# A change to a kernel

A Trainium2 kernel in Tile for eight cores. Each change is traced through the code before it is run; then its result is given, and at the end why.

## The inputs

From the reference program:

~~~python
kernel_name = 'mk_seq_preln_d1_jaxref_r8_b6d8a0'
~~~

The reference program's inputs, by name, type and shape, before any split over the cores:

~~~text
L0_attn_x: bfloat16 [16, 512, 128]
L0_attn_wq: bfloat16 [128, 128]
L0_attn_wk: bfloat16 [128, 128]
L0_attn_wv: bfloat16 [128, 128]
L0_attn_wo: bfloat16 [128, 128]
L0_ffn_wqkv: bfloat16 [2, 128, 1536]
L0_ffn_q_scale: bfloat16 [2, 64]
L0_ffn_k_scale: bfloat16 [2, 64]
L0_ffn_wo: bfloat16 [2, 512, 128]
L0_ffn_ln_g: bfloat16 [2, 128]
L0_ffn_ln_b: bfloat16 [2, 128]
L0_ffn_w1: bfloat16 [2, 128, 682]
L0_ffn_b1: bfloat16 [2, 682]
L0_ffn_w2: bfloat16 [2, 341, 128]
L0_ffn_b2: bfloat16 [2, 128]
~~~

## The kernel

This version passes the check below. Parts that the changes do not touch are left out, as marked.

~~~python
import math
from contextlib import ExitStack
import numpy as np
import ml_dtypes
import concourse.tile as tile
from concourse import bass, mybir
from concourse.libnrt import PhysicalAddress, logical_to_physical_core_id
from concourse.kernels.custom_comms.operand import get_peer_info
BF = mybir.dt.bfloat16
F32 = mybir.dt.float32
I32 = mybir.dt.int32
ACTF = mybir.ActivationFunctionType
ALU = mybir.AluOpType
NB, S, D, HS = 2, 512, 128, 256
HID = 341
RG = [list(range(8))]
CH = ((0, 128), (128, 128), (256, 85))
FILL = 0.65
class _Base:
    def __init__(self, pool, shape, dt, name, tag, bufs, psum):
        self.pool, self.shape, self.dt, self.name = pool, list(shape), dt, name
        self.tag, self.bufs, self.psum = tag, bufs, psum
        self.real = None
        self.acc = []
        self.n = 0
        self.slot = None
        self.end = 0.0
        self.lastpe = None
class _V:
    def __init__(self, base, chain=(), shape=None, box=None):
        self.base, self.chain = base, chain
        self.shape = list(base.shape) if shape is None else shape
        self.box = box
# ... lines 34 to 47 left out
    def _full(self):
        return self.box if self.box is not None else [(0, d) for d in self.base.shape]
    def rearrange(self, pat, **kw):
        def parse(t):
            out, cur = [], None
            for w in t.replace("(", " ( ").replace(")", " ) ").split():
                if w == "(":
                    cur = []
                elif w == ")":
                    out.append(cur)
                    cur = None
                elif cur is not None:
                    cur.append(w)
                else:
                    out.append([w])
            return out
        lhs, rhs = (parse(t) for t in pat.split("->"))
        sz = dict(kw)
        for g, d in zip(lhs, self.shape):
            p = 1
            un = None
            for w in g:
                if w in sz:
                    p *= sz[w]
                else:
                    un = w
            if un is not None:
                sz[un] = d // p
        shape = []
        for g in rhs:
            p = 1
            for w in g:
                p *= sz[w]
            shape.append(p)
        return _V(self.base, self.chain + (("r", pat, kw),), shape, self._full())
    def unsqueeze(self, i):
        s = list(self.shape)
        s.insert(i, 1)
        return _V(self.base, self.chain + (("u", i),), s, self._full())
    def to_broadcast(self, shape):
        return _V(self.base, self.chain + (("b", list(shape)),), list(shape), self._full())
    def bitcast(self, dt):
        return _V(self.base, self.chain + (("c", dt),), self.shape, self._full())
    def get(self):
        b = self.base
        if b.real is None:
            kw = {"tag": b.tag} if b.tag else {}
            b.real = b.pool.tile(b.shape, b.dt, name=b.name, bufs=b.bufs, **kw)
        ap = b.real
        for c in self.chain:
            if c[0] == "g":
                ap = ap[c[1]]
            elif c[0] == "r":
                ap = ap.rearrange(c[1], **c[2])
            elif c[0] == "u":
                ap = ap.unsqueeze(c[1])
            elif c[0] == "b":
                ap = ap.to_broadcast(c[1])
            else:
                ap = ap.bitcast(c[1])
        return ap
# ... lines 109 to 111 left out
    def __init__(self, rec, pool, bufs, psum=False):
        self.rec, self.pool, self.bufs, self.psum = rec, pool, bufs, psum
    def tile(self, shape, dt, name=None, tag="", bufs=None):
        return _V(_Base(self.pool, shape, dt, name, tag, bufs or self.bufs, self.psum))
def _hit(a, b):
    return all(x[0] < y[1] and y[0] < x[1] for x, y in zip(a, b))
def _free(v):
    n = 1
    for d in v.shape[1:]:
        n *= d
    return n
class _Eng:
    def __init__(self, rec, name, real):
        self.rec, self.name, self.real = rec, name, real
    def __getattr__(self, meth):
        def call(*args, **kw):
            return self.rec.add(self.name, getattr(self.real, meth), meth, args, kw)
        return call
class _Macro:
    def __init__(self, rec, cost, lat):
        self.rec, self.c = rec, (cost, lat)
    def __enter__(self):
        self.rec.mac = [None, self.c]
    def __exit__(self, *a):
        self.rec.mac = None
        return False
class Recorder:
    def __init__(self, nc):
        self.nc = nc
        self.ops = []
        for n, e in (("tensor", nc.tensor), ("vector", nc.vector), ("scalar", nc.scalar), ("gpsimd", nc.gpsimd), ("sync", nc.sync)):
            setattr(self, n, _Eng(self, n, e))
        self.grp = None
        self.bonus = 0.0
        self.mac = None
    def cost(self, eng, meth, out, ins, kw):
# ... lines 148 to 161 left out
        if eng == "vector":
            fast = all(v.base.dt == BF for v in ins + [out]) and (meth == "tensor_copy" or not any(v.base.psum for v in ins))
            fast = fast and meth in ("tensor_copy", "tensor_tensor", "tensor_scalar")
            return n / 960.0 * (0.5 if fast else 1.0) + 0.07, 0.12
        if eng == "gpsimd":
            if meth == "memset":
                return 0.1 + n / 2000.0, 0.15
# ... lines 169 to 173 left out
        return 0.1, 0.1
    def add(self, eng, real, meth, args, kw, reads=(), writes=(), cost=None):
        out = kw.get("out", args[0] if args else None)
        vs = [a for a in list(args) + list(kw.values()) if isinstance(a, _V)]
# ... lines 178 to 228 left out
        def fn():
            g = lambda a: a.get() if isinstance(a, _V) else a
            return real(*[g(a) for a in args], **{k: g(a) for k, a in kw.items()})
# ... lines 232 to 239 left out
    def flex(self, choices, *args, **kw):
# ... lines 241 to 243 left out
        def square(out, x, _, op):
            return self.scalar.real.activation(out, x, ACTF.Square)
        def rows(out, x, r, op):
            for c in range(4):
                self.scalar.real.activation(out[:, c], x[:, c], ACTF.Copy, scale=r[:, c, 0:1])
        own = {"square": square, "rows": rows}
        g = lambda a: a.get() if isinstance(a, _V) else a
        for e, m in choices:
# ... lines 252 to 254 left out
            if o is None:
                o = self.add(e, r, m, args, kw)
                alts[e] = (cost, lat, o.fn)
            else:
# ... lines 259 to 262 left out
    def macro(self, cost, lat=0.2):
        return _Macro(self, cost, lat)
    def call(self, eng, fn, reads=(), writes=(), cost=(0.2, 2.0), after=()):
        o = self.add(eng, lambda: fn(), "call", (), {}, reads, writes, cost)
        for a in after:
            o.preds.setdefault(a.idx, 0)
        return o
    def claim(self, o, *views):
        for v in views:
            if v.base not in o.bases:
                o.bases.append(v.base)
                v.base.n += 1
# ... lines 275 to 288 left out
    def issue(self, preload, fill):
# ... lines 290 to 315 left out
        for o in ops:
            if o.table == "gelu":
                gl[o.grp] = gl.get(o.grp, 0) + 1
        t_eng = {e: 0.0 for e in ("tensor", "vector", "scalar", "gpsimd", "sync")}
        ready = {e: [] for e in t_eng}
        def push(o):
            for e in (o.alts or (o.eng,)):
                ready[e].append(o)
        def backlog(e, o, t):
            return sum(p.cost for p in ready[e] if p is not o and not p.alts and p.ready <= t + 0.3 and p.pri + p.bonus > o.pri + o.bonus)
        for o in ops:
            if o.npred == 0:
# ... lines 328 to 411 left out
def input_shard_spec():
    return {"L0_attn_x": (("core_a", "core_b", "hbm"), None, None)}
def _tables():
# ... lines 415 to 452 left out
    def dup(a):
        a = np.concatenate([a, a], axis=1).T
        return np.concatenate([a, a], axis=0)
# ... lines 456 to 461 left out
    mq[:] = np.tile(m.T, (2, 1))
# ... lines 463 to 479 left out
def _exact(tc, ins, cst_d, off, tabs, fin, scr):
    nc = tc.nc
    P = 128
    with ExitStack() as es:
        cp = es.enter_context(tc.sbuf_pool(name="xc", bufs=1))
        wk = es.enter_context(tc.sbuf_pool(name="xw", bufs=2))
        ps_s = es.enter_context(tc.psum_pool(name="xs", bufs=2))
        ps_m = es.enter_context(tc.psum_pool(name="xm", bufs=3))
        ps_a = es.enter_context(tc.psum_pool(name="xa", bufs=1))
        def pm(shape=(P, 512), dt=F32):
            return ps_m.tile(list(shape), dt, name="xpm", tag="pm")
        C = {}
        for n in tabs:
            C[n] = cp.tile([P, tabs[n].shape[1]], BF, name="x_" + n)
            nc.sync.dma_start(out=C[n][:], in_=cst_d[:, off[n]:off[n] + tabs[n].shape[1]])
        I = C["ident"][:]
        x_sb = cp.tile([P, NB * 4, D], BF, name="xx_sb")
        nc.sync.dma_start(out=x_sb[:], in_=ins["L0_attn_x"].rearrange("b (t p) d -> p (b t) d", p=P))
        w1a = cp.tile([P, 4, D], BF, name="xw1a")
        for i, n in enumerate(("wq", "wk", "wv", "wo")):
            nc.sync.dma_start(out=w1a[:, i, :], in_=ins["L0_attn_" + n][:, :])
        wqkv = cp.tile([P, 2, 1536], BF, name="xwqkv")
        nc.sync.dma_start(out=wqkv[:], in_=ins["L0_ffn_wqkv"].rearrange("l d n -> d l n"))
        wo2 = cp.tile([P, 2, 4, D], BF, name="xwo2")
        nc.sync.dma_start(out=wo2[:].rearrange("p l g n -> p (l g) n"), in_=ins["L0_ffn_wo"].rearrange("l (g p) n -> p (l g) n", p=P))
        w1r = cp.tile([P, 2, 2 * HID], BF, name="xw1r")
        nc.sync.dma_start(out=w1r[:], in_=ins["L0_ffn_w1"].rearrange("l d n -> d l n"))
        w2 = cp.tile([P, 2, 3, D], BF, name="xw2")
# ... lines 508 to 512 left out
        rows = cp.tile([1, 2, 512 + 2 * HID], BF, name="xrows")
# ... lines 514 to 518 left out
        one = cp.tile([1, 1], BF, name="xone")
        nc.vector.memset(one[:], 1.0)
        eps = cp.tile([P, 1], F32, name="xeps")
        nc.vector.memset(eps[:], 1e-5)
        wT = {}
        for i, n in enumerate(("q", "k")):
            pt = pm()
            nc.tensor.matmul(pt[:], lhsT=w1a[:, i, :], rhs=C["perm" + n][:], start=True, stop=True)
            wT[n] = cp.tile([P, 512], BF, name="xwT" + n)
            nc.vector.tensor_copy(wT[n][:], pt[:])
        wvo = cp.tile([P, 2, D], BF, name="xwvo")
# ... lines 530 to 533 left out
        def rsqrt(dst, src, tmp, bias):
            nc.scalar.activation(tmp, src, ACTF.Ln, bias=bias)
            nc.scalar.activation(dst, tmp, ACTF.Exp, scale=-0.5)
        def ln_tok(src, dst):
            st = wk.tile([P, 4, 6], F32, name="xst")
            mv = wk.tile([P, 4, 2], F32, name="xmv")
            for t in range(4):
                nc.vector.bn_stats(out=st[:, t, :], in_=src[:, t, :])
            for t in range(4):
                nc.vector.bn_aggr(out=mv[:, t, :], in_=st[:, t, :])
            rs = wk.tile([P, 4, 2], F32, name="xrs")
            rsqrt(rs[:, :, 1], mv[:, :, 1], rs[:, :, 0], eps[:])
            for t in range(4):
                nc.vector.tensor_scalar(dst[:, t, :], src[:, t, :], mv[:, t, 0:1], rs[:, t, 1:2],
                                        op0=ALU.subtract, op1=ALU.mult)
        def transpose4(src, pt):
            for t in range(4):
                nc.tensor.transpose(pt[:, t * P:(t + 1) * P], src[:, t, :], I)
        x1 = cp.tile([P, NB * 4, D], F32, name="xx1")
        xf = cp.tile([P, NB * 4, D], F32, name="xxf")
        def softmax(ss, pr, n, sc, scale):
            mx = wk.tile([P, n], F32, name=f"xmx{n}")
            nc.vector.tensor_reduce(mx[:], ss, axis=mybir.AxisListType.X, op=ALU.max)
            nc.vector.tensor_tensor(ss, ss, mx[:].unsqueeze(2).to_broadcast([P, n, sc]), op=ALU.subtract)
            nc.scalar.activation(pr, ss, ACTF.Exp, scale=scale)
        def attn1(b):
            xs = x_sb[:, 4 * b:4 * b + 4, :]
            xn = wk.tile([P, 4, D], BF, name="xxn")
# ... lines 562 to 564 left out
            xnT = wk.tile([P, S], BF, name="xxnT")
            nc.vector.tensor_copy(xnT[:], pt[:])
            v = wk.tile([P, 4, 16, 9], BF, name="xv")
# ... lines 568 to 572 left out
            merged = wk.tile([P, 4, D], BF, name="xmerged")
            for g in range(4):
                qk = {}
                for n in ("q", "k"):
                    pt = pm()
                    nc.tensor.matmul(pt[:], lhsT=wT[n][:, g * P:(g + 1) * P], rhs=xnT[:], start=True, stop=True)
                    qk[n] = wk.tile([P, S], BF, name="xqk" + n)
                    nc.vector.tensor_tensor(qk[n][:], pt[:], C["tab" + n][:], op=ALU.mult)
                av = ps_a.tile([P, 4, 4, 9], F32, name="xav", tag="pa")
                for jp in range(2):
                    for qt in range(4):
                        w = (qt + 1) * P
                        sc = ps_s.tile([P, 2, 512], F32, name="xsc", tag="sc")
# ... lines 586 to 588 left out
                        ss = wk.tile([P, 2, 512], F32, name="xss")
                        nc.vector.tensor_copy(ss[:, :, 0:w], sc[:, :, 0:w])
                        dg = ss[:, :, w - P:w]
                        nc.gpsimd.affine_select(out=dg, in_=dg, pattern=[[0, 2], [-1, P]], compare_op=ALU.is_ge,
                                                fill=-1e30, base=0, channel_multiplier=1)
                        pr = wk.tile([P, 2, 512], BF, name="xpr")
# ... lines 595 to 599 left out
                        pT = wk.tile([P, 2, 4, P], BF, name="xpT")
# ... lines 601 to 605 left out
                rl = wk.tile([P, 4, 4], F32, name="xrl")
                nc.vector.reciprocal(rl[:], av[:, :, :, 8])
                nc.vector.tensor_tensor(
                    merged[:, :, 32 * g:32 * g + 32].rearrange("p t (h d) -> p t h d", d=8), av[:, :, :, 0:8],
                    rl[:].unsqueeze(3).to_broadcast([P, 4, 4, 8]), op=ALU.mult)
            pt = pm(dt=BF)
            transpose4(merged, pt)
            mT = wk.tile([P, S], BF, name="xmT")
# ... lines 614 to 617 left out
            xb = x1[:, 4 * b:4 * b + 4, :]
            nc.vector.tensor_tensor(xb, py[:], xs, op=ALU.add)
            ln_tok(xb, xf[:, 4 * b:4 * b + 4, :])
        def prep(l):
            w = {}
            pc = pm((P, 16))
            r = rows
            for i, o in enumerate((0, 128, 256, 384)):
                nc.tensor.matmul(pc[:, i:i + 1], lhsT=r[:, l, o:o + P], rhs=one[:], start=True, stop=True)
            col = cp.tile([P, 16], F32, name=f"xcol{l}")
            nc.vector.tensor_copy(col[:, 0:4], pc[:, 0:4])
            lb = cp.tile([P, 1], BF, name=f"xlb{l}")
            nc.vector.tensor_copy(lb[:], pc[:, 3:4])
            for part in range(2):
                for i, (a, n) in enumerate(CH):
                    ci = 4 + part * 3 + i
                    cs = part * HID + a
                    nc.tensor.matmul(pc[0:n, ci:ci + 1], lhsT=r[:, l, 512 + cs:512 + cs + n], rhs=one[:], start=True, stop=False)
                    nc.tensor.matmul(pc[0:n, ci:ci + 1], lhsT=w1r[:, l, cs:cs + n], rhs=lb[:], start=False, stop=True)
                    nc.vector.tensor_copy(col[0:n, ci:ci + 1], pc[0:n, ci:ci + 1])
            w["col"] = col
            w["w1"] = cp.tile([P, 2 * HID], BF, name=f"xw1g{l}")
            nc.vector.tensor_scalar(w["w1"][:], w1r[:, l, :], col[:, 2:3], None, op0=ALU.mult)
            for n, ci in (("cq", 0), ("sq", 0), ("ck", 1), ("sk", 1)):
                w[n] = cp.tile([P, S], BF, name=f"x{n}{l}")
                nc.vector.tensor_scalar(w[n][:], C[n][:], col[:, ci:ci + 1], None, op0=ALU.mult)
            return w
        def to_T(b):
            xbf = wk.tile([P, 4, D], BF, name="xxbf")
            nc.gpsimd.tensor_copy(xbf[:], xf[:, 4 * b:4 * b + 4, :])
            pt = pm(dt=BF)
            transpose4(xbf, pt)
            hT = wk.tile([P, S], BF, name="xhT")
            nc.vector.memset(hT[64:128, 0:1], 0.0)
            nc.vector.tensor_copy(hT[0:64, :], pt[0:64, :])
            nc.vector.tensor_copy(hT[64:128, 1:S], pt[64:128, 0:S - 1])
            return hT
        kT = cp.tile([P, 4, 64 + S], BF, name="xkT")
        nc.vector.memset(kT[:, :, 0:64], 0.0)
        vo = cp.tile([P, 4, 8, 65], BF, name="xvo")
        nc.vector.memset(vo[:, :, :, 64:65], 1.0)
        ve = cp.tile([P, 4, 8, 65], BF, name="xve")
        nc.vector.memset(ve[0:64, 0, :, :], 0.0)
        hid = cp.tile([P, 3, S], BF, name="xhid")
        nc.vector.memset(hid[64:128, 2, :], 0.0)
        nc.vector.memset(hid[96:97, 2, :], 1.0)
        def attn2(b, l, w):
            hT = to_T(b)
            qkA = wk.tile([P, 8, S], BF, name="xqkA")
# ... lines 667 to 672 left out
            qT = wk.tile([P, 4, S], BF, name="xqT")
            for i in range(8):
# ... lines 675 to 677 left out
                sqt = wk.tile([P, S], BF, name="xsqt")
# ... lines 679 to 681 left out
                rn = wk.tile([P, S], F32, name="xrn")
                nc.vector.tensor_scalar(rn[:], pn[:], 1e-24, None, op0=ALU.max)
                nc.scalar.activation(rn[:], rn[:], ACTF.Ln)
                rb = wk.tile([P, S], BF, name="xrb")
                nc.scalar.activation(rb[:], rn[:], ACTF.Exp, scale=-0.5)
                ct, st = (w["cq"], w["sq"]) if i < 4 else (w["ck"], w["sk"])
                t1 = wk.tile([P, S], BF, name="xt1")
                t2 = wk.tile([P, S], BF, name="xt2")
# ... lines 690 to 696 left out
            on = wk.tile([P, 4, 8, 64], BF, name="xon")
            for hd in range(8):
                g, i = divmod(hd, 2)
                r = slice(64 * i, 64 * i + 64)
                sc = ps_s.tile([P, 4, P], F32, name="xsc2", tag="sc")
# ... lines 702 to 706 left out
                ss = wk.tile([P, 4, P], F32, name="xss2")
                nc.vector.tensor_tensor(ss[:], sc[:], C["maskq"][:].unsqueeze(1).to_broadcast([P, 4, P]), op=ALU.add)
                nc.vector.memset(ss[0:64, 0, 0:64], -1e30)
                pr = wk.tile([P, 4, P], BF, name="xpr2")
# ... lines 711 to 714 left out
                p2 = wk.tile([P, 4, P], BF, name="xp2")
# ... lines 716 to 722 left out
                rl = wk.tile([P, 4], F32, name="xrl2")
                nc.vector.reciprocal(rl[:], po[:, :, 64])
                nc.vector.tensor_tensor(on[:, :, hd, :], po[:, :, 0:64], rl[:].unsqueeze(2).to_broadcast([P, 4, 64]), op=ALU.mult)
            oT = wk.tile([P, 4, S], BF, name="xoT")
            for g in range(4):
# ... lines 728 to 735 left out
            xb = xf[:, 4 * b:4 * b + 4, :]
            nc.vector.tensor_tensor(xb, py[:], xb, op=ALU.add)
        def mlp(b, l, w):
            hT = to_T(b)
            hc = pm()
            nc.tensor.matmul(hc[:], lhsT=C["cmat"][:], rhs=hT[:], start=True, stop=True)
            hs = wk.tile([P, S], BF, name="xhs")
            nc.scalar.activation(hs[:], hc[:], ACTF.Square)
            vr = ps_a.tile([P, 4], F32, name="xvr", tag="pa")
            for t in range(4):
                nc.tensor.matmul(vr[:, t:t + 1], lhsT=hs[:, t * P:(t + 1) * P], rhs=C["inv128"][:], start=True, stop=True)
            r0 = wk.tile([P, 4], F32, name="xr0")
            rb4 = wk.tile([P, 4], BF, name="xrb4")
            rsqrt(rb4[:], vr[:], r0[:], eps[:])
            pb = pm((P, 4, P))
            for t in range(4):
                nc.tensor.matmul(pb[:, t, :], lhsT=rb4[:, t:t + 1].to_broadcast([P, P]), rhs=I, start=True, stop=True)
            rb = wk.tile([P, S], BF, name="xrbm")
            nc.scalar.copy(rb[:], pb[:].rearrange("p t q -> p (t q)"))
            hn = wk.tile([P, S], BF, name="xhn")
            nc.vector.tensor_tensor(hn[:], hc[:], rb[:], op=ALU.mult)
            col = w["col"]
            for i, (a, n) in enumerate(CH):
                pg = pm()
                nc.tensor.matmul(pg[0:n, :], lhsT=w["w1"][:, HID + a:HID + a + n], rhs=hn[:], start=True, stop=True)
                gl = wk.tile([P, S], BF, name="xgl")
                nc.scalar.activation(gl[0:n, :], pg[0:n, :], ACTF.Gelu, bias=col[0:n, 7 + i:8 + i])
                pa = pm()
                nc.tensor.matmul(pa[0:n, :], lhsT=w["w1"][:, a:a + n], rhs=hn[:], start=True, stop=True)
                nc.vector.scalar_tensor_tensor(hid[0:n, i, :], pa[0:n, :], col[0:n, 4 + i:5 + i], gl[0:n, :], op0=ALU.add, op1=ALU.mult)
            py = pm((P, 4, D))
            for t in range(4):
                for i, k in enumerate((128, 128, 97)):
                    nc.tensor.matmul(py[:, t, :], lhsT=hid[0:k, i, t * P:(t + 1) * P], rhs=w2[0:k, l, i, :], start=(i == 0), stop=(i == 2))
            xb = xf[:, 4 * b:4 * b + 4, :]
            nc.vector.tensor_tensor(xb, py[:], xb, op=ALU.add)
        attn1(0)
        lw = [prep(0), prep(1)]
        attn1(1)
        for b in range(NB):
            for l in range(2):
                attn2(b, l, lw[l])
                mlp(b, l, lw[l])
            y = wk.tile([P, 4, D], BF, name="xy")
            nc.vector.tensor_tensor(y[:], xf[:, 4 * b:4 * b + 4, :], x1[:, 4 * b:4 * b + 4, :], op=ALU.add)
            nc.sync.dma_start(out=scr[b].rearrange("(t p) d -> p t d", p=P), in_=y[:])
            for h in range(2):
                nc.sync.dma_start(out=fin[:, h, b], in_=scr[b, h * HS:(h + 1) * HS, :].rearrange("(p t) d -> p t d", t=2))
def kernel(tc, ins, outs):
    rnc = tc.nc
    nc = Recorder(rnc)
    out = outs[0]
    P = 128
    tabs = _tables()
    names = list(tabs)
    off = {}
    o = 0
    for n in names:
        off[n] = o
        o += tabs[n].shape[1]
    packed = np.concatenate([tabs[n] for n in names], axis=1)
    cst_d = rnc.inline_tensor(packed, name="cst_pack")
    EXPSET = "natural_log_exp_and_others"
    es0 = ExitStack()
    op = es0.enter_context(tc.sbuf_pool(name="outer", bufs=1))
    opr = _Pool(nc, op, 1, False)
    fin_t = opr.tile([P, 2, NB, 2, D], BF, name="fin")
    good_t = opr.tile([1, 1], I32, name="good")
    every = op.tile([P, 8, 2 * NB * 2 * D], BF, name="every")
    es1 = ExitStack()
    cc = es1.enter_context(tc.collective(replica_groups=RG, shared_outs=[every[:]], sems=3))
    with ExitStack() as es:
        cp = _Pool(nc, es.enter_context(tc.sbuf_pool(name="consts", bufs=1)), 1, False)
        wk = _Pool(nc, es.enter_context(tc.sbuf_pool(name="work", bufs=2)), 2, False)
        fw = _Pool(nc, es.enter_context(tc.sbuf_pool(name="fw", bufs=3)), 3, False)
        a1p = _Pool(nc, es.enter_context(tc.sbuf_pool(name="a1p", bufs=2)), 2, False)
        sm = _Pool(nc, es.enter_context(tc.sbuf_pool(name="sm", bufs=4)), 4, False)
        ps_s = _Pool(nc, es.enter_context(tc.psum_pool(name="ps_s", bufs=1)), 1, True)
        ps_m = _Pool(nc, es.enter_context(tc.psum_pool(name="ps_m", bufs=5)), 5, True)
        ps_a = _Pool(nc, es.enter_context(tc.psum_pool(name="ps_a", bufs=1)), 1, True)
        def pm(shape=(P, 512), dt=F32):
            return ps_m.tile(list(shape), dt, name="pm", tag="pm")
        def ps1(shape=(P, 512), dt=F32):
            return ps_m.tile(list(shape), dt, name="pm", tag="pm")
        def ph(shape):
            return ps_s.tile(list(shape), F32, name="ph", tag="ph")
        x_sb = cp.tile([P, NB, 4, D], BF, name="x_sb")
        xin = ins["L0_attn_x"].rearrange("b (t p) d -> p b t d", p=P)
        C = {}
        grp = (("ident", "cmat", "inv128", "sel"), ("permq", "permk"), ("tabq", "tabk"), ("mask2", "id64", "rot", "esel"), ("cq", "ck", "sq", "sk"))
        hold = (cp, fw, fw, cp, fw)
        def cload(eng, gi):
            a = off[grp[gi][0]]
            e = off[grp[gi][-1]] + tabs[grp[gi][-1]].shape[1]
            kw = {} if hold[gi] is cp else {"tag": "big", "bufs": 8}
            t = hold[gi].tile([P, e - a], BF, name=f"cst{gi}", **kw)
            for n in grp[gi]:
                C[n] = t[:, off[n] - a:off[n] - a + tabs[n].shape[1]]
            eng.dma_start(out=t[:], in_=cst_d[:, a:e])
            return t
        w1a = cp.tile([P, 4, D], BF, name="w1a")
        nc.sync.dma_start(out=x_sb[:, 0], in_=xin[:, 0])
        cload(nc.sync, 0)
        for i, n in enumerate(("wq", "wk")):
            nc.sync.dma_start(out=w1a[:, i, :], in_=ins["L0_attn_" + n][:, :])
        cload(nc.sync, 1)
        for i, n in enumerate(("wv", "wo")):
            nc.sync.dma_start(out=w1a[:, 2 + i, :], in_=ins["L0_attn_" + n][:, :])
        tab1 = cload(nc.sync, 2)
        nc.sync.dma_start(out=x_sb[:, 1], in_=xin[:, 1])
        rows = cp.tile([20, P], BF, name="rows")
        nc.gpsimd.memset(rows[:], 0.0)
        for i, (n, a, e, c) in enumerate((("q_scale", 0, 64, 0), ("q_scale", 0, 64, 64), ("k_scale", 0, 64, 0), ("k_scale", 0, 64, 64),
                                          ("ln_g", 0, P, 0), ("ln_b", 0, P, 0))):
            k = (0, 0, 1, 1, 2, 3)[i]
            nc.sync.dma_start(out=rows[2 * k:2 * k + 2, c:c + e - a], in_=ins["L0_ffn_" + n][:, a:e])
        for part in range(2):
            for i, (a, n) in enumerate(CH):
                k = 4 + 3 * part + i
                nc.sync.dma_start(out=rows[2 * k:2 * k + 2, 0:n], in_=ins["L0_ffn_b1"][:, part * HID + a:part * HID + a + n])
        wqkv = cp.tile([P, 2, 1536], BF, name="wqkv")
        w1r = fw.tile([P, 2, 2 * HID], BF, name="w1r", tag="big", bufs=8)
        wo2 = cp.tile([P, 2, 4, D], BF, name="wo2")
        w2 = cp.tile([P, 2, 3, D], BF, name="w2")
# ... lines 860 to 863 left out
        nc.sync.dma_start(out=w1r[:], in_=ins["L0_ffn_w1"].rearrange("l d n -> d l n"))
        nc.gpsimd.memset(w2[:, :, 2, :], 0.0)
        for l in range(2):
            nc.sync.dma_start(out=w2[:, l, 0:2, :], in_=ins["L0_ffn_w2"][l, 0:256, :].rearrange("(g p) n -> p g n", p=P))
# ... lines 868 to 870 left out
        one = cp.tile([1, 1], BF, name="one")
        nc.vector.memset(one[:], 1.0)
        eps5 = cp.tile([P, 1], F32, name="eps5")
        nc.vector.memset(eps5[:], 1e-5)
        x1T = [cp.tile([P, NB, HS], F32, name=f"x1T{h}") for h in range(2)]
        xfT = [cp.tile([P, NB, HS], F32, name=f"xfT{h}") for h in range(2)]
        kTs, vos, ves, rnTs = {}, {}, {}, {}
        for b in range(NB):
            rnTs[b] = cp.tile([P, HS], BF, name=f"rnT{b}")
            nc.gpsimd.memset(rnTs[b][:], 0.0)
            for l in range(2):
                kTs[b, l] = cp.tile([P, 4, 64 + S], BF, name=f"kT{b}{l}")
                nc.gpsimd.memset(kTs[b, l][:, :, 0:64], 0.0)
                vos[b, l] = cp.tile([P, 4, 8, 65], BF, name=f"vo{b}{l}")
                nc.gpsimd.memset(vos[b, l][:, :, :, 64:65], 1.0)
                ves[b, l] = cp.tile([P, 4, 8, 65], BF, name=f"ve{b}{l}")
                nc.gpsimd.memset(ves[b, l][0:64, 0, :, :], 0.0)
        hids = []
        if True:
            hid = cp.tile([P, 3, S], BF, name="hid")
            nc.gpsimd.memset(hid[64:128, 2, :], 0.0)
            nc.gpsimd.memset(hid[96:97, 2, :], 1.0)
            hids += [hid, hid]
        carry = [cp.tile([P, NB, 1], BF, name=f"carry{s}") for s in range(4)]
        id32 = cp.tile([P, P], F32, name="id32")
        nc.gpsimd.tensor_copy(id32[:], C["ident"])
        F2, EV, EV2 = (("vector", "tensor_tensor"), ("gpsimd", "tensor_tensor")), (("scalar", "copy"), ("vector", "tensor_copy")), (("vector", "tensor_copy"), ("scalar", "copy"))
        CP3 = (("vector", "tensor_copy"), ("scalar", "copy"), ("gpsimd", "tensor_copy"))
        wT = {}
        for i, n in enumerate(("q", "k")):
            pt = ps1()
            nc.tensor.matmul(pt[:], lhsT=w1a[:, i, :], rhs=C["perm" + n], start=True, stop=True)
            wT[n] = fw.tile([P, 512], BF, name="wT" + n, tag="rb")
            nc.flex(EV, wT[n][:], pt[:])
        wvo = cp.tile([P, 2, D], BF, name="wvo")
        pt = ps1((P, 2, D))
        for i in range(2):
            nc.tensor.matmul(pt[:, i, :], lhsT=w1a[:, 2 + i, :], rhs=C["ident"], start=True, stop=True)
        nc.flex(EV, wvo[:], pt[:])
        EXPSET_ = "natural_log_exp_and_others"
        def rsq(dst, src, eps, n):
            ln = sm.tile([P, n], F32, name="ln")
            nc.scalar.activation(ln[:], src, ACTF.Ln, bias=eps)
            nc.scalar.activation(dst, ln[:], ACTF.Exp, scale=-0.5)
        RL = cp.tile([P, 256], F32, name="RL")
        def check_rows():
            ext = sm.tile([P, 2], F32, name="ext")
            nc.vector.tensor_reduce(ext[:, 0:1], RL[:], axis=mybir.AxisListType.X, op=ALU.max)
            nc.vector.tensor_reduce(ext[:, 1:2], RL[:], axis=mybir.AxisListType.X, op=ALU.min)
            okb = sm.tile([P, 2], BF, name="okb")
            nc.vector.tensor_scalar(okb[:, 0:1], ext[:, 0:1], 1e20, None, op0=ALU.is_le)
            nc.vector.tensor_scalar(okb[:, 1:2], ext[:, 1:2], 1e-20, None, op0=ALU.is_ge)
            pc = pm((1, 1))
            nc.tensor.matmul(pc[:], lhsT=okb[:, 0:1], rhs=okb[:, 1:2], start=True, stop=True)
            nc.vector.tensor_copy(good_t[:], pc[:])
        A1 = {}
        def proj1(b):
            xs = x_sb[:, b]
            st = sm.tile([P, 4, 6], F32, name="st")
            mv = sm.tile([P, 4, 2], F32, name="mv")
            for t in range(4):
                nc.vector.bn_stats(out=st[:, t, :], in_=xs[:, t, :])
            for t in range(4):
                nc.vector.bn_aggr(out=mv[:, t, :], in_=st[:, t, :])
            rs = sm.tile([P, 4], F32, name="rs")
            rsq(rs[:], mv[:, :, 1], eps5[:], 4)
            xn = a1p.tile([P, 4, D], BF, name="xn")
            for t in range(4):
                nc.vector.tensor_scalar(xn[:, t, :], xs[:, t, :], mv[:, t, 0:1], rs[:, t:t + 1],
                                        op0=ALU.subtract, op1=ALU.mult)
            pt = ps1(dt=BF)
            for t in range(4):
                nc.tensor.transpose(pt[:, t * P:(t + 1) * P], xn[:, t, :], C["ident"])
            xnT = a1p.tile([P, S], BF, name="xnT")
            nc.flex(EV2, xnT[:], pt[:])
            v = cp.tile([P, 4, 16, 9], BF, name=f"v{b}")
            nc.gpsimd.memset(v[:, :, :, 8:9], 1.0)
            qk = [fw.tile([P, 2, 2, S], BF, name=f"qk{b}{i}", tag="big", bufs=8) for i in range(2)]
            A1[b] = (qk, v)
            def qkp(g):
                for i, n in enumerate(("q", "k")):
                    pt = (ps1, pm)[i]()
                    nc.tensor.matmul(pt[:], lhsT=wT[n][:, g * P:(g + 1) * P], rhs=xnT[:], start=True, stop=True)
                    nc.vector.tensor_tensor(qk[g // 2][:, g % 2, i], pt[:], C["tab" + n], op=ALU.mult)
            qkp(0)
            pv = ps1((P, 4, D))
            for t in range(4):
                nc.tensor.matmul(pv[:, t, :], lhsT=xnT[:, t * P:(t + 1) * P], rhs=wvo[:, 0, :], start=True, stop=True)
            nc.flex(EV2, v[:, :, :, 0:8], pv[:].rearrange("p t (h d) -> p t h d", d=8))
            for g in range(1, 4):
                qkp(g)
        def attn1(b, h):
            qk, v = A1[b]
            av = ps_a.tile([P, 2, 16, 9], F32, name="av", tag="pa")
            units = (((0, 256), (1, 128)),) if h == 0 else (((0, 256), (1, 256)), ((2, 256), (3, 128)))
            def avs(g, js, where):
                for i, j in enumerate(js):
                    hd = 4 * g + j
                    with nc.macro(0.06 + 0.025 * (6 if h == 0 else 14) / 2):
                        for q2 in range(2):
                            qt = 2 * h + q2
                            for kt in range(qt + 1):
                                pr, pi, w = where[i, kt]
                                c0 = w - HS + q2 * P
                                nc.tensor.matmul(av[:, q2, hd, :], lhsT=pr[:, pi + c0:pi + c0 + P], rhs=v[:, kt, hd, :],
                                                 start=(kt == 0), stop=(kt == qt))
            pend = []
            for g in range(4):
                for jp in range(2):
                    js = (2 * jp, 2 * jp + 1)
                    where = {}
                    for parts in units:
                        tot = sum(w for _, w in parts)
                        scs = [pm((P, 2 * HS)) for _ in js]
                        with nc.macro(tot / 1900.0 + 0.08):
                            o = 0
                            for kt, w in parts:
# ... lines 988 to 992 left out
                        for i, j in enumerate(js):
                            pr = a1p.tile([P, 2 * HS], BF, name=f"pr{b}", bufs=5)
# ... lines 995 to 999 left out
                            if parts[0][0] == 2 * h:
                                dg = pr[:, 0:2 * HS].rearrange("p (k w) -> p k w", k=2)[:, :, 0:P]
                                nc.gpsimd.affine_select(out=dg, in_=dg, pattern=[[0, 2], [1, P]], compare_op=ALU.is_ge,
                                                        fill=0.0, base=0, channel_multiplier=-1)
                    pend.append((g, js, where))
# ... lines 1005 to 1009 left out
            merged = a1p.tile([P, 2, 16, 8], BF, name="merged")
            nc.vector.reciprocal(rl, av[:, :, :, 8])
            nc.vector.tensor_tensor(merged[:], av[:, :, :, 0:8], rl.unsqueeze(3).to_broadcast([P, 2, 16, 8]), op=ALU.mult)
            pt = ps1((P, HS), BF)
            for t in range(2):
                nc.tensor.transpose(pt[:, t * P:(t + 1) * P], merged[:, t].rearrange("p h d -> p (h d)"), C["ident"])
            mT = a1p.tile([P, HS], BF, name="mT")
# ... lines 1017 to 1022 left out
        def lnT(src, dst):
            hc = ph((P, NB, HS))
            nc.tensor.matmul(hc[:], lhsT=C["cmat"], rhs=src, start=True, stop=True)
            hs = wk.tile([P, S], BF, name="hs")
# ... lines 1027 to 1030 left out
            rb4 = sm.tile([P, 4], BF, name="rb4")
            rsq(rb4[:], vr[:], eps5[:], 4)
            pb = pm((P, 4, P))
            for t in range(4):
                nc.tensor.matmul(pb[:, t, :], lhsT=rb4[:, t:t + 1].to_broadcast([P, P]), rhs=C["ident"], start=True, stop=True)
            rb = wk.tile([P, NB, HS], BF, name="rbm")
            nc.scalar.copy(rb[:], pb[:].rearrange("p (b t) q -> p b (t q)", b=NB))
            nc.vector.tensor_tensor(dst, hc[:], rb[:], op=ALU.mult)
        HT = {}
        last_act = [None]
        fins = {}
        def ln2(h):
            x1b = wk.tile([P, NB, HS], BF, name="x1b", tag="gl", bufs=3)
            nc.flex(CP3, x1b[:], x1T[h][:])
            lnT(x1b[:], xfT[h][:])
            HT[h, 0] = to_h(h, 0)
        lw = [None, None]
        cols = cp.tile([P, 20], F32, name="cols")
        lbs = cp.tile([P, 2], BF, name="lbs")
        b1c = cp.tile([P, 2, 6], F32, name="b1c")
        def prep(l):
            w = {}
            if l == 0:
                pc = pm((P, 20), BF)
                nc.tensor.transpose(pc[:], rows[:], C["ident"][0:20, 0:20])
                nc.vector.tensor_copy(cols[:], pc[:])
                nc.vector.tensor_copy(lbs[:], pc[:, 6:8])
            col = cols[:].rearrange("p (k l) -> p l k", l=2)[:, l, :]
            pb = pm((P, 6))
# ... lines 1060 to 1064 left out
            for ci in range(6):
                n = CH[ci % 3][1]
                nc.vector.tensor_tensor(b1c[0:n, l, ci:ci + 1], pb[0:n, ci:ci + 1], col[0:n, 4 + ci:5 + ci], op=ALU.add)
            w["w1"] = cp.tile([P, 2 * HID], BF, name=f"w1g{l}")
            nc.vector.tensor_scalar(w["w1"][:], w1r[:, l, :], col[:, 2:3], None, op0=ALU.mult)
            w["c"] = cp.tile([P, 2, S], BF, name=f"tc{l}")
            w["s"] = cp.tile([P, 2, S], BF, name=f"ts{l}")
# ... lines 1072 to 1075 left out
        def to_h(h, s):
            hT = wk.tile([P, NB, HS + 2], BF, name=f"hT{h}")
            if h == 0:
                nc.gpsimd.memset(hT[64:128, :, 0:1], 0.0)
            else:
                nc.gpsimd.tensor_copy(hT[64:128, :, 0:1], carry[s][64:128])
            nc.flex(CP3, hT[64:128, :, 1:HS + 1], xfT[h][64:128])
            nc.flex(CP3, hT[0:64, :, 0:HS], xfT[h][0:64])
            if h == 0:
                nc.gpsimd.tensor_copy(carry[s][64:128], hT[64:128, :, HS:HS + 1])
            return hT
        def attn2(b, h, l):
# ... lines 1088 to 1091 left out
            qkA = fw.tile([P, 2, 2, 2, HS], BF, name="qkA", tag="big", bufs=8)
            tq = fw.tile([P, 2, 2, 2, HS], BF, name="tq", tag="big", bufs=8)
            ss = ph((P, 2, 16))
            t1s, t2s = [], []
            for gp in range(2):
# ... lines 1097 to 1104 left out
                nc.flex(F2 + (("scalar", "square"),), sqt, qkA[:, gp], qkA[:, gp], op=ALU.mult)
                with nc.macro(0.25):
                    for a, j, t in [(a, j, t) for a in range(2) for j in range(2) for t in range(2)]:
                            ci = 8 * a + 4 * gp + 2 * j
                            nc.tensor.matmul(ss[:, t, ci:ci + 2], lhsT=sqt[:, a, j, t * P:(t + 1) * P], rhs=C["sel"], start=True, stop=True)
            yb = sm.tile([P, 32], BF, name="yb")
            lnt = sm.tile([P, 32], F32, name="lnt")
            nc.vector.tensor_scalar(lnt[:], ss[:].rearrange("p t c -> p (t c)"), 1e-24, None, op0=ALU.max)
            for gp in range(2):
                t1 = tq[:, gp]
                nc.flex(F2, t1, qkA[:, gp], w["c"][:, :, hsl].unsqueeze(2).to_broadcast([P, 2, 2, HS]), op=ALU.mult)
                t1s.append(t1)
            rsq(yb[:], lnt[:], 0.0, 32)
# ... lines 1118 to 1121 left out
            for gp in range(2):
                t2 = qkA[:, gp]
                nc.flex(F2, t2, qkA[:, gp], w["s"][:, :, hsl].unsqueeze(2).to_broadcast([P, 2, 2, HS]), op=ALU.mult)
                t2s.append(t2)
            pvs = []
# ... lines 1127 to 1136 left out
            qT = fw.tile([P, 4, HS], BF, name="qT")
            on = fw.tile([P, 2, 8, 64], BF, name="on")
            for gp in range(2):
                rb = fw.tile([P, 2, 2, HS], BF, name="rb", tag="rb")
# ... lines 1141 to 1153 left out
            for gp in range(2):
                p2 = fw.tile([P, 2, 2, 4, 64], BF, name="p2")
                scs = [pm((P, 2, 4, 64)) for _ in range(2)]
                with nc.macro(0.6):
                    for i in range(2):
                        nc.tensor.matmul(scs[i][:].rearrange("p j w q -> p (j w) q"), lhsT=C["mask2"][64 * i:64 * i + 64],
                                         rhs=C["id64"][64 * i:64 * i + 64].unsqueeze(1).to_broadcast([64, 8, 64]), start=True, stop=False)
                    for j in range(2):
                        g = 2 * gp + j
# ... lines 1163 to 1170 left out
                for m2 in range(2):
                    m = 2 * h + m2
                    po = pm((P, 4, 65))
                    with nc.macro(0.32):
                        for j, i, par in [(j, i, par) for j in range(2) for i in range(2) for par in range(2)]:
                                vv = (vo if par else ve)[:, m, 4 * gp + 2 * j + i, :]
# ... lines 1177 to 1181 left out
                    nc.flex((("vector", "tensor_tensor"), ("scalar", "rows")), on[:, m2, 4 * gp:4 * gp + 4, :], po[:, :, 0:64],
                            rl.unsqueeze(2).to_broadcast([P, 4, 64]), op=ALU.mult)
            oT = fw.tile([P, 4, HS], BF, name="oT")
            pt = pm((P, 4, HS), BF)
# ... lines 1186 to 1190 left out
            for g in range(4):
                nc.tensor.matmul(py[:], lhsT=wo2[:, l, g, :], rhs=oT[:, g, :], start=(g == 0), stop=(g == 3))
            nc.vector.tensor_tensor(xfT[h][:, b, :], py[:], xfT[h][:, b, :], op=ALU.add)
        def mlp(h, l):
            w = lw[l]
            hid = hids[h]
            hT = to_h(h, 2 * l + 1)
            hn_ = wk.tile([P, NB, HS], BF, name="hn")
            lnT(hT[:, :, 0:HS], hn_[:])
            hn = hn_[:].rearrange("p b t -> p (b t)")
            if l == 1:
                xx = x1T[h]
                nc.gpsimd.tensor_tensor(xx[:], xfT[h][:], x1T[h][:], op=ALU.add)
            nc.grp = (h, l)
            gls, pgs, mms = [], [], []
# ... lines 1206 to 1209 left out
            for i, (a, n) in enumerate(CH):
                gl = wk.tile([P, S], BF, name="gl", tag="gl", bufs=3)
# ... lines 1212 to 1216 left out
            for i, (a, n) in enumerate(CH):
                gl = gls[i]
                pa = pm()
                nc.tensor.matmul(pa[0:n, :], lhsT=w["w1"][:, a:a + n], rhs=hn, start=True, stop=True)
                nc.vector.scalar_tensor_tensor(hid[0:n, i, :], pa[0:n, :], b1c[0:n, l, i:i + 1], gl[0:n, :], op0=ALU.add, op1=ALU.mult)
            if l == 0:
                py = pm((P, NB, HS))
                for i, k in enumerate((128, 128, 97)):
                    nc.tensor.matmul(py[:], lhsT=w2[0:k, l, i, :], rhs=hid[0:k, i, :], start=(i == 0), stop=(i == 2))
                nc.vector.tensor_tensor(xfT[h][:], py[:], xfT[h][:], op=ALU.add)
                HT[h, 1] = to_h(h, 2)
            else:
                py = pm((P, NB, 2, D))
                for b in range(NB):
                    for t in range(2):
                        c0 = b * HS
# ... lines 1233 to 1236 left out
        BONUS = {"attn1(0,0)": 183.8, "attn1(1,0)": 186.7, "proj1(0)": -148.0, "proj1(1)": 222.1, "prep(0)": 8.2, "prep(1)": 148.2, "attn1(0,1)": 106.3, "attn1(1,1)": 26.7, "ln2(0)": 392.4, "attn2(0,0,0)": 82.3, "attn2(1,0,0)": 91.1, "mlp(0,0)": 31.1, "mlp(1,0)": -308.9, "attn2(0,1,0)": 487.9, "ln2(1)": 25.1, "mlp(1,1)": 110.6, "attn2(0,0,1)": -189.3, "attn2(1,0,1)": 11.8, "attn2(1,1,0)": 10.0, "attn2(0,1,1)": -0.1, "attn2(1,1,1)": -0.5, "mlp(0,1)": 18.3}
        nc.bonus = BONUS.get('proj1(0)', 0.0)
        proj1(0)
        nc.bonus = BONUS.get('proj1(1)', 0.0)
        proj1(1)
        nc.bonus = BONUS.get('prep(0)', 0.0)
        prep(0)
        nc.bonus = BONUS.get('prep(1)', 0.0)
        prep(1)
        nc.bonus = BONUS.get('attn1(0,0)', 0.0)
        attn1(0, 0)
        nc.bonus = BONUS.get('attn1(1,0)', 0.0)
        attn1(1, 0)
        nc.bonus = BONUS.get('ln2(0)', 0.0)
        ln2(0)
        nc.bonus = BONUS.get('attn2(0,0,0)', 0.0)
        attn2(0, 0, 0)
        nc.bonus = BONUS.get('attn2(1,0,0)', 0.0)
        attn2(1, 0, 0)
        nc.bonus = BONUS.get('mlp(0,0)', 0.0)
        mlp(0, 0)
        nc.bonus = BONUS.get('attn1(0,1)', 0.0)
        attn1(0, 1)
        nc.bonus = BONUS.get('attn1(1,1)', 0.0)
        attn1(1, 1)
        nc.bonus = BONUS.get('ln2(1)', 0.0)
        ln2(1)
        nc.bonus = BONUS.get('attn2(0,0,1)', 0.0)
        attn2(0, 0, 1)
        nc.bonus = BONUS.get('attn2(1,0,1)', 0.0)
        attn2(1, 0, 1)
        nc.bonus = BONUS.get('attn2(0,1,0)', 0.0)
        attn2(0, 1, 0)
        nc.bonus = BONUS.get('attn2(1,1,0)', 0.0)
        attn2(1, 1, 0)
        nc.bonus = BONUS.get('mlp(0,1)', 0.0)
        mlp(0, 1)
        nc.bonus = BONUS.get('mlp(1,0)', 0.0)
        mlp(1, 0)
        nc.bonus = BONUS.get('attn2(0,1,1)', 0.0)
        attn2(0, 1, 1)
        nc.bonus = BONUS.get('attn2(1,1,1)', 0.0)
        attn2(1, 1, 1)
        nc.bonus = BONUS.get('mlp(1,1)', 0.0)
        mlp(1, 1)
        nc.bonus = 0.0
        check_rows()
        sets = {"exp": EXPSET, "gelu": "gelu_and_others"}
        sets = {"exp": EXPSET, "gelu": "gelu_and_others"}
        with tc.manual_schedule():
            rnc.scalar.preload_act_table_set(EXPSET)
            warm = cp.pool.tile([P, 512], BF, name="warm")
            rnc.gpsimd.memset(warm[:], 0.0)
            wps = ps_s.pool.tile([P, 512], F32, name="wps", tag="wps", bufs=1)
            def keep_warm():
                rnc.tensor.matmul(wps[:], lhsT=warm[:, 0:P], rhs=warm[:], start=True, stop=True)
            nc.issue(lambda t: rnc.scalar.preload_act_table_set(sets[t]), keep_warm)
    fin = fin_t.get()
    scr = rnc.dram_tensor("scr", [NB, S, D], BF)
    ov = out.rearrange("(r b) (h p t) d -> h b p r (t d)", b=NB, h=2, t=2)
    ev = every[:].rearrange("p r (h b f) -> h b p r f", h=2, b=NB)
    half = NB * 2 * D
    def peers(arm):
        rank, node = arm.logical % 8, arm.node_id_4
        return rank, [PhysicalAddress.from_phys(logical_to_physical_core_id(arm.logical - rank + r, node), node_id=node) for r in range(8)]
    def to_zero(arm, rank, pas, h0, n, sem):
        cc.remote_dma(every[:, rank, h0 * half:(h0 + n) * half], fin[:, h0:h0 + n].rearrange("p h b t d -> p (h b t d)"),
                      remote_sem=cc.sems[sem], pid=pas[0].pnc, routing_id=pas[0].rid,
                      dma_engine_mask=get_peer_info(arm.pa, pas[0]).peer_dma_mask)
    def bits(a, b):
        return bin(get_peer_info(a, b).peer_dma_mask).count("1")
    for arm in tc.SwitchCoreId([mybir.EngineType.Pool], n=256):
        rank, pas = peers(arm)
        if rank:
            to_zero(arm, rank, pas, 0, 1, 0)
        else:
            cc.wait_entry_barrier(synchronizes=[every[:]])
            cc.wait_inc(cc.sems[0], sum(bits(pas[r], pas[0]) for r in range(1, 8)), acquire=[every[:, 1:8]])
            for r in range(1, 8):
                cc.remote_sem_update(cc.sems[2], pid=pas[r].pnc, routing_id=pas[r].rid,
                                     dma_engine_mask=get_peer_info(arm.pa, pas[r]).peer_dma_mask, release=[every[:, 1:8]])
    good = rnc.values_load(good_t.get()[0:1, 0:1], min_val=0, max_val=P)
    with tc.If(good < P) as bad:
        _exact(tc, ins, cst_d, off, tabs, fin, scr)
        for arm in tc.SwitchCoreId([mybir.EngineType.Pool], n=256):
            rank, pas = peers(arm)
            if rank:
                cc.wait_inc(cc.sems[2], bits(pas[0], arm.pa), acquire=[every[:], fin[:]], block_collective=True)
                to_zero(arm, rank, pas, 0, 2, 1)
    with bad.Else():
        for arm in tc.SwitchCoreId([mybir.EngineType.Pool], n=256):
            rank, pas = peers(arm)
            if rank:
                cc.rebase()
                to_zero(arm, rank, pas, 1, 1, 1)
                cc.wait_inc(cc.sems[2], bits(pas[0], arm.pa), acquire=[every[:]], block_collective=True)
    for arm in tc.SwitchCoreId([mybir.EngineType.Pool, mybir.EngineType.SP, mybir.EngineType.Activation], n=256):
        rank, pas = peers(arm)
        if rank == 0:
            for h in range(2):
                rnc.sync.dma_start(out=ov[h, :, :, 0].rearrange("b p f -> p b f"), in_=fin[:, h].rearrange("p b t d -> p b (t d)"))
            cc.wait_inc(cc.sems[1], sum(bits(pas[r], pas[0]) for r in range(1, 8)), acquire=[every[:, 1:8]])
            for h in range(2):
                for b in range(NB):
                    (rnc.sync, rnc.scalar)[b].dma_start(out=ov[h, b][:, 1:8], in_=ev[h, b][:, 1:8])
    es1.close()
    es0.close()
~~~

## The check

Each version is built for the chip and then run in the instruction-level simulator with its race detector on. The run must end, and the outputs must be finite and agree with the reference within bounds. A version can fail by a data race, a semaphore race, a deadlock, NaN or inf, wrong values, a read of memory that it has not written, or a refusal by the build. The simulator fills memory that was never written with NaN and refuses most reads of bytes that still belong to an earlier tile. Tile gives a tile its slot at its first write; tiles of one tag take their slots in the order in which the code first writes them, while other ready work may be reordered; a deadlock over slots is found when the kernel is built. The race detector takes semaphore waits and drains, with what follows from them, as order. Queue order serves between TensorE's matmuls and transposes, except in the row-tile case below; on another engine it does not order a compute instruction's write after an earlier compute instruction's read, whatever the distance. It also counts as data races, when nothing orders them, two engines on one PSUM bank and 32-partition quadrant, reads included; two matmuls from different row tiles of one tiling mode into one bank and quadrant; and two Pool instructions in which different Q7 cores both read or both write the same 16 partitions, the cores being counted from each operand's start partition. A wait on an engine's compute instruction covers its earlier compute instructions. Most reads of SBUF or PSUM bytes last written under another tensor's name are refused, padding included.

## Change 1, to the kernel above

~~~diff
--- before.py
+++ after.py
@@ -800,10 +800,11 @@
     op = es0.enter_context(tc.sbuf_pool(name="outer", bufs=1))
     opr = _Pool(nc, op, 1, False)
     fin_t = opr.tile([P, 2, NB, 2, D], BF, name="fin")
-    good_t = opr.tile([1, 1], I32, name="good")
+    good_t = opr.tile([P, 1], I32, name="good")
     every = op.tile([P, 8, 2 * NB * 2 * D], BF, name="every")
+    flags = op.tile([P, 8], I32, name="flags")
     es1 = ExitStack()
-    cc = es1.enter_context(tc.collective(replica_groups=RG, shared_outs=[every[:]], sems=3))
+    cc = es1.enter_context(tc.collective(replica_groups=RG, shared_outs=[every[:], flags[:]], sems=4))
     with ExitStack() as es:
         cp = _Pool(nc, es.enter_context(tc.sbuf_pool(name="consts", bufs=1)), 1, False)
         wk = _Pool(nc, es.enter_context(tc.sbuf_pool(name="work", bufs=2)), 2, False)
@@ -920,8 +921,8 @@
             okb = sm.tile([P, 2], BF, name="okb")
             nc.vector.tensor_scalar(okb[:, 0:1], ext[:, 0:1], 1e20, None, op0=ALU.is_le)
             nc.vector.tensor_scalar(okb[:, 1:2], ext[:, 1:2], 1e-20, None, op0=ALU.is_ge)
-            pc = pm((1, 1))
-            nc.tensor.matmul(pc[:], lhsT=okb[:, 0:1], rhs=okb[:, 1:2], start=True, stop=True)
+            pc = pm((P, 1))
+            nc.tensor.matmul(pc[:], lhsT=okb[:, 0:1].to_broadcast([P, P]), rhs=okb[:, 1:2], start=True, stop=True)
             nc.vector.tensor_copy(good_t[:], pc[:])
         A1 = {}
         def proj1(b):
@@ -1283,6 +1284,7 @@
         check_rows()
         sets = {"exp": EXPSET, "gelu": "gelu_and_others"}
         sets = {"exp": EXPSET, "gelu": "gelu_and_others"}
+        rnc.gpsimd.memset(flags[:], 0)
         with tc.manual_schedule():
             rnc.scalar.preload_act_table_set(EXPSET)
             warm = cp.pool.tile([P, 512], BF, name="warm")
@@ -1315,6 +1317,16 @@
             for r in range(1, 8):
                 cc.remote_sem_update(cc.sems[2], pid=pas[r].pnc, routing_id=pas[r].rid,
                                      dma_engine_mask=get_peer_info(arm.pa, pas[r]).peer_dma_mask, release=[every[:, 1:8]])
+    for arm in tc.SwitchCoreId([mybir.EngineType.Pool], n=256):
+        rank, pas = peers(arm)
+        if rank:
+            cc.remote_dma(flags[:, rank:rank + 1], good_t.get()[:], remote_sem=cc.sems[3], pid=pas[0].pnc, routing_id=pas[0].rid,
+                          dma_engine_mask=get_peer_info(arm.pa, pas[0]).peer_dma_mask)
+        else:
+            cc.wait_inc(cc.sems[3], sum(bits(pas[r], pas[0]) for r in range(1, 8)), acquire=[flags[:, 1:8]])
+            rnc.gpsimd.tensor_copy(flags[0:1, 0:1], good_t.get()[0:1])
+            for k in (4, 2, 1):
+                rnc.gpsimd.tensor_tensor(flags[0:1, 0:k], flags[0:1, 0:k], flags[0:1, k:2 * k], op=ALU.add)
     good = rnc.values_load(good_t.get()[0:1, 0:1], min_val=0, max_val=P)
     with tc.If(good < P) as bad:
         _exact(tc, ins, cst_d, off, tabs, fin, scr)
@@ -1330,14 +1342,25 @@
                 cc.rebase()
                 to_zero(arm, rank, pas, 1, 1, 1)
                 cc.wait_inc(cc.sems[2], bits(pas[0], arm.pa), acquire=[every[:]], block_collective=True)
-    for arm in tc.SwitchCoreId([mybir.EngineType.Pool, mybir.EngineType.SP, mybir.EngineType.Activation], n=256):
+    every_good = rnc.values_load(flags[0:1, 0:1], min_val=0, max_val=8 * P)
+    def store(h):
+        for b in range(NB):
+            (rnc.sync, rnc.scalar)[b].dma_start(out=ov[h, b][:, 1:8], in_=ev[h, b][:, 1:8])
+    IO = [mybir.EngineType.Pool, mybir.EngineType.SP, mybir.EngineType.Activation]
+    with tc.If(every_good >= 8 * P):
+        for arm in tc.SwitchCoreId(IO, n=256):
+            if arm.logical % 8 == 0:
+                store(0)
+    for arm in tc.SwitchCoreId(IO, n=256):
         rank, pas = peers(arm)
         if rank == 0:
             for h in range(2):
                 rnc.sync.dma_start(out=ov[h, :, :, 0].rearrange("b p f -> p b f"), in_=fin[:, h].rearrange("p b t d -> p b (t d)"))
             cc.wait_inc(cc.sems[1], sum(bits(pas[r], pas[0]) for r in range(1, 8)), acquire=[every[:, 1:8]])
-            for h in range(2):
-                for b in range(NB):
-                    (rnc.sync, rnc.scalar)[b].dma_start(out=ov[h, b][:, 1:8], in_=ev[h, b][:, 1:8])
+            store(1)
+    with tc.If(every_good < 8 * P):
+        for arm in tc.SwitchCoreId(IO, n=256):
+            if arm.logical % 8 == 0:
+                store(0)
     es1.close()
     es0.close()
~~~

### Trace

1. Hunks in order.
 - `good_t` grows from `[1, 1]` to `[P, 1]` I32. A new outer tile `flags`, `[P, 8]` I32, becomes a second shared output. The collective has 4 semaphores, indices 0 to 3.
 - `check_rows`: `pc` becomes `[P, 1]`, and lhsT is `okb[:, 0:1]` broadcast to `[P, P]`.
 - `rnc.gpsimd.memset(flags[:], 0)` is added before `manual_schedule`.
 - New Pool switch: ranks 1 to 7 send `good_t` into rank 0's `flags[:, rank]` on sems[3]. Rank 0 waits, copies its own flag and sums columns.
 - Tail: `every_good` is loaded. The h=0 stores of columns 1:8 move into an `If` before the sems[1] wait, or into a second `If` after it.

2. The flag value. The matmul has K=128, M=128, N=1. Each output partition holds the sum over k of okb0[k]·okb1[k], which is 128 when all rows pass. `nc.vector.tensor_copy(good_t[:], pc[:])` writes all 128 partitions as I32. Does the broadcast operand have a legal form? `rb4[:, t:t + 1].to_broadcast([P, P])` is a stationary operand of the same form, with the same dtype and partition count, and the recorder's `to_broadcast` handles `okb` identically. The output is 4 bytes of one bank. `start=True` begins a fresh group. This closes, and the remote DMA of `good_t.get()[:]` reads only bytes that this copy wrote under `good`.

3. Space and shapes. `flags` takes 32 bytes of data per partition, `good_t` 4. The growth is small. The remote operand `flags[:, r:r+1]` and the source `[P, 1]` both have 128 partitions of 4 bytes. For r=1 that is bytes 4 to 7, for r=4 bytes 16 to 19, for r=7 bytes 28 to 31. No two senders overlap.

4. sems[3] count. Rank r sends once with `get_peer_info(arm.pa, pas[0]).peer_dma_mask`. Rank 0 waits for the sum over r=1..7 of the bit count of that same mask. Nothing else increments index 3, and `sems=4` makes it valid. The wait needs every increment, so no subset meets it. sems[0], sems[1] and sems[2] keep their counts.

5. Could the new wait deadlock? Rank r's Pool sends the sems[0] data, then the flag, and only afterwards, inside `If` or `Else`, waits for sems[2]. Rank 0's Pool waits for sems[0], updates sems[2] on the peers, then waits for sems[3]. Every flag send lies before its sender's first sems[2] wait. No cycle appears, whether `good` is 128 or less.

6. The sum on rank 0. Column 0 receives `good_t.get()[0:1]`. k=4: columns 0..3 gain columns 4..7. k=2: 0..1 gain 2..3. k=1: column 0 gains column 1, giving 8·128 = 1024, the `max_val`. Input and output column ranges coincide exactly or are disjoint. All operands are SBUF int32 on partition 0, so one Q7 core does the work, and Tile adds the waits between dependent instructions. The Trainium skill's GPSIMD page gives an exact integer add for all-int32 operands. No fault in the arithmetic.

7. Initialisation on other ranks. Ranks 1 to 7 read `flags[0:1, 0:1]` in `values_load`, and their arm never writes it. The local memset wrote it, giving 0. They take the `< 8 * P` branch, whose switch arm stores nothing for them. No unwritten read.

8. The memset on rank 0. It writes all 8 columns, including 1..7, which the peers later write remotely. Question: what orders rank 0's memset before peer r's remote write into `flags[:, r]`? Rank 0's own wait on sems[3] orders the remote write before the later sum; it says nothing of the memset against that write. Local program order on rank 0 does not constrain rank 7's DMA.

9. Possible edges from rank 0 to rank r. The sems[2] update leaves rank 0 after the sems[0] wait, but rank r waits for it only in `If`/`Else`, after its flag send was issued. sems[0], sems[1] and sems[3] run from r to 0. What remains is the collective's own readiness signalling. The collective is entered at `cc = es1.enter_context(...)`, ahead of all computation, while the memset is traced after that entry. A ready signal created at entry can only cover earlier accesses to `flags`, of which there are none. `cc.wait_entry_barrier(synchronizes=[every[:]])` is rank 0's wait for its peers, names only `every`, and is no signal to them about the memset.

10. Does the same question arise for `every` in the original? No local instruction writes `every`: remote DMAs write columns 1:8, and rank 0's own column is stored from `fin`. So readiness at entry sufficed there. `flags` is the first shared output with a local write after entry. In practice the memset is likely early, since it is a ready Pool instruction, and a peer's flag comes late; yet that is timing, not a semaphore. If the ready signal were instead emitted after the memset, the pair would be ordered; the lines printed show no such placement.

11. The early stores. With `every_good` at 1024, `store(0)` on rank 0 reads `ev[0, b][:, 1:8]`, bytes landed under sems[0]. Good peers then write only h=1 through `to_zero(arm, rank, pas, 1, 1, 1)`, a disjoint half. A bad peer resends both halves, but then the sum is below 1024 and h=0 is stored after the sems[1] wait. Output slices `ov[0, b]` and `ov[1, b]` are disjoint, and only one of the two `If`s runs. The move closes.

12. Weighing. Arithmetic, counts, branches and the early stores hold. The one open place is rank 0's `memset(flags[:], 0)` against the seven remote writes to columns 1..7: both write the same SBUF bytes, and no semaphore seen leads from the memset to a sender. The forecast is a data race on `flags`; the remaining doubt is when the collective emits its ready signals.

Verdict before the run: it fails with a data race (chance of passing: 33 in 100).

### Result

The version failed with a data race.

~~~text
concourse.bass_interp.WorkerRaceCondition: Worker process crashed during simulation: 1 (exit code 1)
Worker 1 raised bass_rust.RaceCondition: Multi-core race on flags_98: prior op issued by core 0, current op issued by core 3 (detected on core 0)
WRITE(flags_98) without proper synchronization with prior op WRITE(flags_98) which is core 0 Pool instruction #17, but this WRITE is only synchronized with core 0 Pool instructions through #4.
Prior Instruction I-126 :  PL Memset wait:S[DMAHOSTGEN0_88]>=16 out=[dt.int32@flags_98_set:[[8, 128], [1, 8]]] mode=Const constant=0  layer=timed_kernel
Current Instruction I-3883 :  PL RemoteDMAHostgenTriggerAnt wait:S[monotonic_255]>=R[Pool_monotonic_255_cnt] out=[dt.int32@flags_98_set+3:[[8, 128], [1, 1]]] in=[dt.int32@good_3273_set:[[1, 128], [1, 1]]] local_sem_update=SyncUpdate(sync_type='semaphore', id=120, ant_name='DMAHOSTGEN2_88', update_mode='sem-add-imm', update_value=16, update_reg=None) dma_engine_masks=[65535] alu_ops=[0] n_srcs=[1] n_dsts=[1] dst_core_ids=[4] dst_routing_ids=[0] dst_write_sems=[104] dst_write_sem_names=['collective_3_88'] src_core_ids=[256] src_read_sems=[256] src_read_sem_names=['']  layer=timed_kernel
Prior Instruction Traceback:
File "kernel.py", line 1287, in kernel
rnc.gpsimd.memset(flags[:], 0)
Current Instruction Traceback:
File "kernel.py", line 1323, in kernel
cc.remote_dma(flags[:, rank:rank + 1], good_t.get()[:], remote_sem=cc.sems[3], pid=pas[0].pnc, routing_id=pas[0].rid,
~~~

## Trying a fix

Steps 8 and 9 found it: core 0's `rnc.gpsimd.memset(flags[:], 0)`, Pool instruction #17, races with core 3's send into column 3 (`flags_98_set+3`), synchronized only through #4. Only column 0 needs a local value, so the memset should leave peer columns alone.

~~~diff
--- before.py
+++ after.py
@@ -1285,5 +1285,5 @@
         sets = {"exp": EXPSET, "gelu": "gelu_and_others"}
         sets = {"exp": EXPSET, "gelu": "gelu_and_others"}
-        rnc.gpsimd.memset(flags[:], 0)
+        rnc.gpsimd.memset(flags[:, 0:1], 0)
         with tc.manual_schedule():
             rnc.scalar.preload_act_table_set(EXPSET)
~~~

Peers write only columns 1 to 7, now untouched locally until the acquire on sems[3]; column 0 still holds a zero for the load on ranks 1 to 7. Disjoint strided remote writes into `every` already pass, so bytes between them should not count. No semaphore count or space total changes. The remaining risk is a second fault hidden behind this one, in the flag sum or the early stores inside the `If`. Chance of passing: 71 in 100.

The patched version passed the check.

The patched version passed, which confirms that the part of the early memset over columns 1 to 7 was the fault; it was not run on a chip. The patch cures it, adds no wait and gives up nothing of the change. Local writes to columns 1 to 3 remain in the sum, but they follow the acquire on sems[3]. The pass does not tell which of the two `every_good` branches ran.

## Why change 1 failed

The rule is that accesses by different cores to the same bytes, at least one of them a write, need a semaphore path from the first to the second. Rank 0's `wait_inc` on sems[3] gives such a path to its own later accesses of the buffers in `acquire=`, and holds no peer's send. Before the change no local instruction wrote a shared output, so readiness signalled at entry was enough. The added memset comes after entry, and nothing led from it to the peers' sends.

Were the memset to land after a flag, that peer's flag would be lost, but the send needs the peer's `good_t`, written at the end of `check_rows`, while the memset is early in rank 0's Pool order; no run shows such a loss. On a chip, the loss of a flag is therefore possible but not shown by the code or message: only timing, and no semaphore, keeps the memset first.

The trace in hindsight. The forecast was right, and steps 8 to 10 decided it. Step 12's remaining doubt, when readiness is signalled, is settled by the message: the ordering reaches only part of rank 0's Pool work, short of the memset. Step 5's picture is loose in one point: "Rank 0's Pool waits for sems[0], updates sems[2] on the peers, then waits for sems[3]"; a `wait_inc` on one of `cc.sems` without `block_collective=True` itself executes nothing. Its no-cycle conclusion is unaffected. Steps 4 and 6 recount correctly: seven senders, and 8·128 = 1024. Step 7 needs a local value in column 0 alone, which the patched version keeps. It also retains the early stores, as step 11 expected.

To carry over. When a buffer is added to a collective's shared outputs, look for local accesses to it after the collective is entered. Each must be ordered against every remote write to the same bytes: either a semaphore leads from the access to the sender before it writes, or the access waits for the count that the remote write raises.
